# A change to a kernel

A Trainium2 kernel in raw Bass. Each change is traced through the code before it is run; then its result is given, and at the end why.

## The inputs

From the reference program:

~~~python
kernel_name = 'mk_seq_preln_d2_jaxref_r4_5c98be'
~~~

The reference program's inputs, by name, type and shape:

~~~text
L0_attn_x: float32 [8, 1024, 256]
L0_attn_Wq: float32 [256, 256]
L0_attn_Wk: float32 [256, 256]
L0_attn_Wv: float32 [256, 256]
L0_ffn_w_gate: float32 [704, 256]
L0_ffn_w_up: float32 [704, 256]
L0_ffn_w_down: float32 [256, 704]
L1_attn_Wq: float32 [256, 256]
L1_attn_bq: float32 [256]
L1_attn_Wk: float32 [256, 256]
L1_attn_bk: float32 [256]
L1_attn_Wv: float32 [256, 256]
L1_attn_bv: float32 [256]
L1_attn_Wo: float32 [256, 256]
L1_attn_bo: float32 [256]
L1_attn_proj: float32 [64, 16]
L1_attn_W1: float32 [1024, 256]
L1_attn_b1: float32 [1024]
L1_attn_W2: float32 [256, 1024]
L1_attn_b2: float32 [256]
L1_attn_g2: float32 [256]
L1_attn_be2: float32 [256]
L1_attn_g3: float32 [256]
L1_attn_be3: float32 [256]
L1_ffn_ln_gamma: float32 [256]
L1_ffn_ln_beta: float32 [256]
L1_ffn_fc1_q: int32 [256, 1024]
L1_ffn_fc1_scales: float32 [2, 1024]
L1_ffn_fc1_bias: float32 [1024]
L1_ffn_fc2_q: int32 [1024, 256]
L1_ffn_fc2_scales: float32 [8, 256]
L1_ffn_fc2_bias: float32 [256]
~~~

## The kernel

This version passes the check below. Parts that the changes do not touch are left out, as marked.

~~~python
from contextlib import ExitStack
import numpy as np
import concourse.bass as bass
from concourse import mybir
F32 = mybir.dt.float32
F32R = mybir.dt.float32r
I32 = mybir.dt.int32
ALU = mybir.AluOpType
ACT = mybir.ActivationFunctionType
AX = mybir.AxisListType
P = 128
B, S, D = 8, 1024, 256
KD = D // P
TB = S // P
T = B * TB
EPS = 1e-5
BANK = 512
MASKED = -1e30
class Tally:
    def __init__(self, eng, sem, per=0):
        self.eng, self.sem, self.per, self.base, self.n = eng, sem, per, 0, 0
    def turn(self, i):
        self.base, self.n = i * self.per, 0
    def add(self, instruction):
        instruction.then_inc(self.sem, 1)
        self.n += 1
    def wait(self):
        self.eng.wait_ge(self.sem, self.base + self.n)
    def close(self):
        assert self.n == self.per, (self.n, self.per)
# ... lines 31 to 34 left out
        self.ident = self.sbuf("ident", [P, P])
# ... lines 36 to 42 left out
    def sem(self, name):
        return self.ctx.enter_context(self.nc.semaphore(name))
# ... lines 45 to 69 left out
def split(dve, parts, value, step):
    hi, lo = parts
    step.add(dve.tensor_copy(hi, value))
    step.wait()
    step.add(dve.tensor_tensor(lo, value, hi.bitcast(F32), ALU.subtract))
def product(pe, out, lhsT, rhs, start=True, stop=True):
    pe.matmul(out, lhsT[0], rhs[0], start=start, stop=False)
    pe.matmul(out, lhsT[0], rhs[1], start=False, stop=False)
    return pe.matmul(out, lhsT[1], rhs[0], start=False, stop=stop)
def part(pair, *index):
    return tuple(a[index] for a in pair)
# ... lines 81 to 83 left out
    nc, ident = core.nc, core.ident
# ... lines 85 to 115 left out
        outer, core.ctx = core.ctx, ctx
        sbuf, psum, sem = core.sbuf, core.psum, core.sem
        x, ident = core.x, core.ident
# ... lines 119 to 134 left out
        ps_turn = [psum(f"a_ps_turn{s}", [P, BANK]) for s in range(2)]
# ... lines 136 to 138 left out
        ln_step = sem("a_ln_step")
# ... lines 140 to 144 left out
        proj_done = sem("a_proj_done")
# ... lines 146 to 151 left out
        out_done = sem("a_out_done")
# ... lines 153 to 155 left out
        before = [sum(banks[:i]) for i in range(TB + 1)]
# ... lines 157 to 175 left out
            def normalise(b):
                step.turn(b)
                moments.take(dve, step, [x[:, b * TB + j, :] for j in range(TB)])
                moments.combine(dve, step, var_eps[:, :], EPS).then_inc(var_ready, 1)
                dve.wait_ge(rstd_ready, b + 1)
                dve.wait_ge(xn_turned, 4 * b + 1)
                for j in range(TB):
                    dve.tensor_scalar(xn[:, j, :], x[:, b * TB + j, :], moments.mean[:, j:j + 1], rstd[:, j:j + 1],
                                      ALU.subtract, ALU.mult).then_inc(xn_ready, 1)
                step.close()
# ... lines 186 to 314 left out
        core.ctx = outer
# ... lines 316 to 318 left out
def pipeline(eng, turns, phases, unroll=2):
    depth = max(lag for lag, _ in phases)
    first = -(-(depth + 2) // unroll) * unroll
    end = turns - (turns - first) % unroll
    def alone(s):
        for lag, run in phases:
# ... lines 325 to 344 left out
    def __init__(self, core, name, n, slots=1):
# ... lines 346 to 374 left out
def fp4_layer(core, gate_dram, up_dram, down_dram):
    nc = core.nc
    with ExitStack() as ctx:
        outer, core.ctx = core.ctx, ctx
        sbuf, psum, sem = core.sbuf, core.psum, core.sem
        x, ident = core.x, core.ident
# ... lines 381 to 453 left out
        core.ctx = ctx
        N = T // G
        SLOTS = 3
# ... lines 457 to 472 left out
        core.ctx = outer
# ... lines 474 to 478 left out
        n_turned, n_hi, n_lo = sem("f_n_turned"), sem("f_n_hi"), sem("f_n_lo")
# ... lines 480 to 514 left out
            def statistics(t, s):
                stat_tally.turn(t)
                moments[s].take(dve, stat_tally, [x[:, G * t + j, :] for j in range(G)])
                moments[s].combine(dve, stat_tally, var_eps[:, s, :], EPS).then_inc(var_ready, 1)
                stat_tally.close()
            def normalise(t, s):
                n_tally.turn(t)
                dve.wait_ge(rstd_ready, t + 1)
                wait_count(dve, n_turned, t - SLOTS + 1)
                for j in range(G):
                    n_tally.add(dve.tensor_scalar(n_q[s][:, j * D:(j + 1) * D], x[:, G * t + j, :],
                                                  moments[s].mean[:, j:j + 1], rstd[:, s, j:j + 1], ALU.subtract, ALU.mult))
                n_tally.wait()
                n_fp4.scales(dve, n_tally, n_q[s][:, :], s)
                n_tally.wait()
                n_tally.close()
                dve.sem_inc(n_scaled, 1)
# ... lines 532 to 568 left out
        def _(act):
# ... lines 570 to 583 left out
            def high_h(j):
                def phase(t, s):
# ... lines 586 to 589 left out
                    act.activation(hi[0:FL, full:KF * P], ps_h[0:FL, full:KF * P], ACT.Copy).then_inc(h_hi, 1)
# ... lines 591 to 593 left out
        def _(pe):
            def turn_n(t, s):
# ... lines 596 to 602 left out
                mm.then_inc(n_turned, 1)
            def widen(j, which):
                w, ps, done, read = ((gate_w, ps_gate, gate_done, silu_ready), (up_w, ps_up, up_done, up_ready))[which]
# ... lines 606 to 626 left out
            def narrow(j):
                def phase(t, s):
# ... lines 629 to 631 left out
                    for c in range(KF):
                        rows = P if c < KF - 1 else FL
                        mm = product(pe, ps_down[:, j * D:(j + 1) * D], part(h_T[j], slice(0, rows), slice(c * P, (c + 1) * P)),
                                     part(down_w, slice(0, rows), c), start=(c == 0), stop=(c == KF - 1))
                    mm.then_inc(down_done, 1)
                return phase
            pipeline(pe, N, [(4, turn_n), (8, turn_h(0)), (5, widen(0, 0)), (5, widen(0, 1)), (8, turn_h(1)),
                             (5, widen(1, 0)), (5, widen(1, 1)), (8, narrow(0)), (8, narrow(1))], SLOTS)
        core.ctx = outer
HEADS, DH, M = 16, 16, 64
KEPS = 1e-4
PAIRS = HEADS // 2
VW = DH + 1
HC = HEADS // KD
def performer_attention(core, dram, attn_dram):
    nc = core.nc
    outer = core.ctx
    with ExitStack() as ctx:
        core.ctx = ctx
        sbuf, psum = core.sbuf, core.psum
        x, ident, mean, rstd = core.x, core.ident, core.mean, core.rstd
# ... lines 653 to 657 left out
        bias = {n: sbuf(f"p_b{n}", [P, KD]) for n in "kq"}
        bv = sbuf("p_bv", [P, D])
        square_sum = sbuf("p_square_sum", [P, KD, HEADS])
        keps = sbuf("p_keps", [P, P])
        ones = sbuf("p_ones", [HEADS, P])
        with ExitStack() as prep:
# ... lines 664 to 671 left out
            def _(sync):
# ... lines 673 to 675 left out
                for n in "kq":
                    sync.dma_start(bias[n][:, :], dram[f"p_b{n}"]).then_inc(loaded, 16)
                sync.dma_start(bv[:, :], dram["p_bv"].partition_broadcast(P)).then_inc(loaded, 16)
                sync.wait_ge(cleared, 1)
                for h in range(HC):
                    sync.dma_start(raw_proj[h * DH:(h + 1) * DH, h * M:(h + 1) * M], dram["p_projT"]).then_inc(loaded, 16)
            @block.gpsimd
            def _(pool):
                pool.memset(raw_proj[:, :], 0.0).then_inc(cleared, 1)
                pool.memset(keps[:, :], KEPS).then_inc(made, 1)
                pool.memset(ones[:, :], 1.0).then_inc(made, 1)
                pool.memset(square_sum[:, :, :], 0.0).then_inc(made, 1)
                pool.wait_ge(made, 3)
                for c in range(KD):
                    pool.memset(square_sum[:, c, c * HC:(c + 1) * HC], 0.5 * DH ** -0.5).then_inc(made, 1)
                pool.wait_ge(made, 3 + KD)
                for c in range(KD):
                    part_c = square_sum[:, c, c * HC:(c + 1) * HC]
                    pool.affine_select(out=part_c, in_=part_c, compare_op=ALU.is_ge, fill=0.0, base=0,
                                       pattern=[[-DH, HC]], channel_multiplier=1).then_inc(made, 1)
                    pool.wait_ge(made, 4 + KD + 2 * c)
                    pool.affine_select(out=part_c, in_=part_c, compare_op=ALU.is_ge, fill=0.0, base=DH - 1,
                                       pattern=[[DH, HC]], channel_multiplier=-1).then_inc(made, 1)
                pool.wait_ge(made, 3 + 3 * KD)
            @block.vector
            def _(dve):
                step = Tally(dve, w_step)
                dve.wait_ge(loaded, 16 * LOADS)
                for k, n in enumerate("kvq"):
                    split(dve, part(w[n], slice(None)), raw[:, k], step)
                step.add(dve.tensor_scalar(raw_proj[:, :], raw_proj[:, :], DH ** -0.25, None, ALU.mult))
                step.wait()
                split(dve, part(proj, slice(None)), raw_proj[:, :], step)
                step.wait()
        core.ctx = ctx
# ... lines 711 to 713 left out
        nT = pair("p_nT", [P, KD, S])
        kqT = pair("p_kqT", [P, KD, S])
        squares = sbuf("p_squares", [P, 2, KD, BANK])
        v = sbuf("p_v", [P, TB, HEADS, VW])
        halfsq_k, halfsq_q = (sbuf(f"p_halfsq_{e}", [P, TB, HEADS]) for e in "kq")
        kf = sbuf("p_kf", [P, TB, HEADS * M])
        kmax = sbuf("p_kmax", [P, TB, HEADS])
        kmax_all = sbuf("p_kmax_all", [P, HEADS])
        stab_col = sbuf("p_stab_col", [HEADS, 1])
        stab_diag = sbuf("p_stab_diag", [HEADS, HEADS])
        k_shift = sbuf("p_k_shift", [P, TB, HEADS])
        q_shift = sbuf("p_q_shift", [P, 2, HEADS])
        qf = [sbuf(f"p_qf{s}", [P, HEADS * M]) for s in range(2)]
        qfT = kf[:, :, :].rearrange("p t (k q) -> p t k q", k=PAIRS)
        ctx_pair = sbuf("p_ctx_pair", [P, PAIRS, 2 * VW])
        inv_den = sbuf("p_inv_den", [P, 2, HEADS])
        mixed = [sbuf(f"p_mixed{s}", [P, D]) for s in range(2)]
        mixedT = [sbuf(f"p_mixedT{s}", [P, KD * P]) for s in range(2)]
        attn = [sbuf(f"p_attn{s}", [P, 2, D]) for s in range(2)]
        ps_turn = psum("p_ps_turn", [P, 2 * BANK])
        ps_feat = [psum(f"p_ps_feat{s}", [P, 2 * BANK]) for s in range(2)]
        ps_a = psum("p_ps_a", [P, BANK])
        ps_b = psum("p_ps_b", [P, BANK])
# ... lines 737 to 743 stand in the diff
        proj_done = sem("p_proj_done")
        kq_hi, kq_lo, v_ready = sem("p_kq_hi"), sem("p_kq_lo"), sem("p_v_ready")
        halfsq_done, halfsq_copied = sem("p_halfsq_done"), sem("p_halfsq_copied")
        kf_done, kf_copied = sem("p_kf_done"), sem("p_kf_copied")
        kmax_ready, kmax_turned = sem("p_kmax_ready"), sem("p_kmax_turned")
        stab_ready, stab_spread, k_shift_ready = sem("p_stab_ready"), sem("p_stab_spread"), sem("p_k_shift_ready")
        k_shifted, k_exp = sem("p_k_shifted"), sem("p_k_exp")
        ctx_done, ctx_copied = sem("p_ctx_done"), sem("p_ctx_copied")
        qf_done, q_shifted, q_exp = sem("p_qf_done"), sem("p_q_shifted"), sem("p_q_exp")
        qf_turned, qfT_ready = sem("p_qf_turned"), sem("p_qfT_ready")
        out_done, mixed_ready = sem("p_out_done"), sem("p_mixed_ready")
        mixed_turned, mixedT_ready = sem("p_mixed_turned"), sem("p_mixedT_ready")
        attn_done = sem("p_attn_done")
        attn_copied = sem("p_attn_copied")
        attn_stored = [sem(f"p_attn_stored{s}") for s in range(2)]
        block = ctx.enter_context(nc.Block())
        @block.sync
        def _(sync):
            for s in range(2):
                sync.sem_inc(attn_stored[s], 1)
            with sync.Fori(0, B) as b:
                for g in range(TB // 2):
                    sync.wait_ge(attn_copied, b * TB + 2 * g + 3)
                    sync.dma_start(tiles_of(attn_dram)[:, bass.ds(b * TB + 2 * g, 2), :],
                                   attn[g % 2][:, :, :]).then_inc(attn_stored[g % 2], 16)
            for s in range(2):
                sync.wait_ge(attn_stored[s], 16 * B * TB // 4 + 1)
        @block.gpsimd
        def _(pool):
            with pool.Fori(0, B) as b:
                pool.wait_ge(var_ready, b + 1)
                pool.tensor_tensor(rstd[:, bass.ds(b * TB, TB)], var_eps[:, :], core.minus_half[:, :],
                                   ALU.pow).then_inc(rstd_ready, 1)
                pool.wait_ge(k_shift_ready, b + 1)
                for i in range(TB):
                    f = kf[:, i, :].rearrange("p (h m) -> p h m", h=HEADS)
# ... lines 780 to 1059 stand in the diff
GM = 4
NM = T // GM
RING = 4
BEHIND = 4
class Mlp:
    N, WIDE, Z = 1, 2, 3
    def __init__(self, core, name, func):
        def pair(n, shape):
            return tuple(core.sbuf(f"{name}_{n}_{e}", shape, F32R) for e in ("hi", "lo"))
        self.core, self.name, self.func, self.pair = core, name, func, pair
        self.w1, self.w2 = pair("w1", [P, KD, FM]), pair("w2", [P, FC, D])
        self.b1 = core.sbuf(f"{name}_b1", [P, FC])
        self.scale, self.shift = core.sbuf(f"{name}_scale", [P, KD]), core.sbuf(f"{name}_shift", [P, KD])
    def allocate(self, outer):
        core, name = self.core, self.name
        self.n = [core.sbuf(f"{name}_n{s}", [P, GM, D]) for s in range(2)]
        self.h = core.sbuf(f"{name}_h", [P, KD, BANK])
# ... lines 1077 to 1082 left out
        core.ctx = outer
        self.n_ready = core.sem(f"{name}_n_ready")
        self.n_turned = core.sem(f"{name}_n_turned")
# ... lines 1086 to 1093 left out
    def wait_z(self, eng, t):
        eng.wait_ge(self.z_added, FC * (t + 1))
    def tensor(self, pe):
        ident = self.core.ident
        def turn_n(t, s):
            pe.wait_ge(self.n_ready, t + 1)
            for c in range(KD):
                wait_count(pe, self.h_ready, KD * (t - 1) + c + 1)
                for j in range(GM):
                    mm = pe.transpose(self.ps_n[:, c * BANK + j * P:c * BANK + (j + 1) * P],
                                      self.n[s][:, j, c * P:(c + 1) * P], ident[:, :])
                mm.then_inc(self.n_turned, 1)
        def widen(f):
            def phase(t, s):
# ... lines 1108 to 1110 left out
                for c in range(KD):
                    mm = product(pe, self.ps_wide[f % 2][:, :], part(self.w1, slice(None), c, slice(f * P, (f + 1) * P)),
                                 part(self.h2[s], slice(None), c), start=(c == 0), stop=(c == KD - 1))
                mm.then_inc(self.wide_done, 1)
            return phase
        def narrow(f):
            def phase(t, s):
# ... lines 1118 to 1120 left out
                for j in range(GM):
                    hi, lo = part(self.a2, slice(None), f, slice(j * P, (j + 1) * P))
                    z = self.ps_z[s][:, j * D:(j + 1) * D]
                    for k, (a, w) in enumerate(((hi, self.w2[0]), (hi, self.w2[1]), (lo, self.w2[0]))):
                        mm = pe.matmul(z, a, w[:, f, :], start=(f == 0 and k == 0 and j % 2 == 0),
                                       stop=(f == FC - 1 and k == 2),
                                       skip_group_check=True)
# ... lines 1128 to 1136 left out
    def scalar(self, act):
        def scale_n(t, s):
            for c in range(KD):
                act.wait_ge(self.n_turned, KD * t + c + 1)
                wait_count(act, self.h_lo, KD * (t - 1) + c + 1)
                act.activation(self.h[:, c, :], self.ps_n[:, c * BANK:(c + 1) * BANK], ACT.Identity,
                               scale=self.scale[:, c:c + 1], bias=self.shift[:, c:c + 1]).then_inc(self.h_ready, 1)
        def activate(f):
            def phase(t, s):
                act.wait_ge(self.wide_done, FC * t + f + 1)
                wait_count(act, self.a_lo, FC * t + f + 1 - RING)
                act.activation(self.a[f % RING][:, :], self.ps_wide[f % 2][:, :], self.func,
                               bias=self.b1[:, f:f + 1])
                wait_count(act, self.z_added, FC * (t - 1) + f + 1)
                act.activation(self.a2[0][:, f, :], self.ps_wide[f % 2][:, :], self.func,
                               bias=self.b1[:, f:f + 1]).then_inc(self.a_ready, 1)
# ... lines 1153 to 1156 left out
    def split_h(self, dve):
        def phase(t, s):
            for c in range(KD):
                hi, lo = part(self.h2[s], slice(None), c)
# ... lines 1161 to 1164 left out
                dve.tensor_tensor(lo, self.h[:, c, :], hi.bitcast(F32), ALU.subtract).then_inc(self.h_lo, 1)
        return phase
    def split_a(self, dve, *chunks):
        def phase(t, s):
            for f in chunks:
                dve.wait_ge(self.a_ready, FC * t + f + 1)
                dve.tensor_tensor(self.a2[1][:, f, :], self.a[f % RING][:, :], self.a2[0][:, f, :].bitcast(F32),
                                  ALU.subtract).then_inc(self.a_lo, 1)
        return phase
def performer_mlp(core, dram, attn_dram):
    nc, outer = core.nc, core.ctx
    with ExitStack() as ctx:
        core.ctx = ctx
# ... lines 1178 to 1181 left out
        with ExitStack() as prep:
# ... lines 1183 to 1197 left out
            def _(dve):
# ... lines 1199 to 1203 left out
                step.wait()
        core.ctx = ctx
        attn = [sbuf(f"m_attn{s}", [P, GM, D]) for s in range(2)]
# ... lines 1207 to 1212 left out
        sem = core.sem
# ... lines 1214 to 1312 left out
        core.ctx = outer
# ... lines 1314 to 1316 left out
        core.ctx = ctx
# ... lines 1318 to 1348 left out
        core.ctx = ctx
# ... lines 1350 to 1354 left out
        sem = core.sem
# ... lines 1356 to 1383 left out
            def statistics(t, s):
                tally.turn(t)
                moments.take(dve, tally, [x[:, GM * t + j, :] for j in range(GM)])
                tally.add(moments.combine(dve, tally, var[:, 1, :], 0.0))
                tally.wait()
                tally.add(dve.tensor_scalar(var[:, 0, :], var[:, 1, :], EPS, None, ALU.add))
                tally.wait()
                dve.tensor_scalar(var[:, 1, :], var[:, 1, :], 1.0 + EPS, EPS * EPS, ALU.mult, ALU.add).then_inc(var_ready, 1)
            def normalise(t, s):
                tally.turn(t)
                tally.n = VARIANCE + 1
                dve.wait_ge(root_ready, t + 1)
                wait_count(dve, mlp.n_turned, KD * (t - 1))
                for j in range(GM):
                    tally.add(dve.tensor_scalar(mlp.n[s][:, j, :], x[:, GM * t + j, :], moments.mean[:, j:j + 1],
                                                root[:, 1, j:j + 1], ALU.subtract, ALU.mult))
                tally.wait()
                dve.sem_inc(mlp.n_ready, 1)
                tally.add(dve.scalar_tensor_tensor(shift[:, :], moments.mean[:, :], -1.0, root[:, 0, :], ALU.mult, ALU.mult))
                tally.add(dve.tensor_scalar(gain[:, :], root[:, 0, :], 1.0, None, ALU.add))
                tally.wait()
                tally.close()
                for j in range(GM):
                    dve.tensor_scalar(x[:, GM * t + j, :], x[:, GM * t + j, :], gain[:, j:j + 1], shift[:, j:j + 1],
                                      ALU.mult, ALU.add).then_inc(res_made, 1)
# ... lines 1409 to 1426 left out
        core.ctx = outer
# ... lines 1428 to 1453 left out
        core = Core(nc, ctx)
# ... lines 1455 to 1462 left out
            attn = nc.dram_tensor("attn", [B, S, D], F32).ap()
# ... lines 1464 to 1481 left out
~~~

## The check

Each version is built for the chip and then run in the instruction-level simulator with its race detector on. The run must end, and the outputs must be finite and agree with the reference within bounds. A version can fail by a data race, a semaphore race, a deadlock, NaN or inf, wrong values, a read of memory that it has not written, or a refusal by the build. The simulator fills memory that was never written with NaN and refuses most reads of bytes that still belong to an earlier tile.

## Change 1, to the kernel above

~~~diff
--- before.py
+++ after.py
@@ -737,7 +737,7 @@
         core.ctx = outer
         sem = core.sem
         ones_set = sem("p_ones_set")
-        ln_step, small_step = sem("p_ln_step"), sem("p_small_step")
+        ln_step, kmax_step, tail_step, out_step = sem("p_ln_step"), sem("p_kmax_step"), sem("p_tail_step"), sem("p_out_step")
         var_ready, rstd_ready, n_ready = sem("p_var_ready"), sem("p_rstd_ready"), sem("p_n_ready")
         n_turned = sem("p_n_turned")
         nT_hi, nT_lo = sem("p_nT_hi"), sem("p_nT_lo")
@@ -780,280 +780,328 @@
                     pool.wait_ge(kf_copied, b * TB + i + 1)
                     pool.tensor_tensor(f, f, k_shift[:, i, :].unsqueeze(2).broadcast_to([P, HEADS, M]),
                                        ALU.subtract).then_inc(k_shifted, 1)
+        SLOTS = TB + 2
+        FRONT = ["t0 t1", "t2 t3", "k0 k1", "k2 k3", "v0 v1 s0", "v2 v3 s1", "f0 f1", "f2 f3", "f4 f5", "f6 f7"]
+        def front_pieces(slot):
+            return [(e[0], int(e[1:])) for e in FRONT[slot].split()]
+        def bank_of(fill):
+            half, c = fill // 2, fill % 2
+            return (ps_feat[half][:, c * BANK:(c + 1) * BANK], slice(half * BANK, (half + 1) * BANK), c)
+        def run(tail, merged):
+            def loop(eng):
+                merged(None, 0)
+                with eng.Fori(0, B - 1) as b:
+                    tail(b, False)
+                    merged(b, b + 1)
+                tail(B - 1, True)
+                merged(B - 1, None)
+            return loop
         @block.vector
         def _(dve):
             ln = Tally(dve, ln_step, moments.steps)
-            small = Tally(dve, small_step, TB + 1 + 2 * TB + TB)
-            def normalise(b):
+            small_k = Tally(dve, kmax_step, TB)
+            small_t = Tally(dve, tail_step, 1 + 2 * TB)
+            small_o = Tally(dve, out_step, TB)
+            def statistics(b):
                 ln.turn(b)
                 moments.take(dve, ln, [x[:, b * TB + j, :] for j in range(TB)])
                 moments.combine(dve, ln, var_eps[:, :], EPS, mean=mean[:, bass.ds(b * TB, TB)]).then_inc(var_ready, 1)
+                ln.close()
+            def normalise(b, tiles, wait_turned):
                 dve.wait_ge(rstd_ready, b + 1)
-                dve.wait_ge(n_turned, 4 * b + 1)
-                for j in range(TB):
+                if wait_turned:
+                    dve.wait_ge(n_turned, 4 * b)
+                for j in tiles:
                     dve.tensor_scalar(n[:, j, :], x[:, b * TB + j, :], mean[:, bass.ds(b * TB + j, 1)],
                                       rstd[:, bass.ds(b * TB + j, 1)], ALU.subtract, ALU.mult).then_inc(n_ready, 1)
-                ln.close()
             def split_proj(b, k, fill):
-                half, c = fill // 2, fill % 2
-                cols = slice(half * BANK, (half + 1) * BANK)
+                bank, cols, c = bank_of(fill)
                 dve.wait_ge(kq_hi, b * 8 + 4 * k + fill + 1)
-                dve.scalar_tensor_tensor(kqT[1][:, c, cols], ps_feat[fill // 2][:, (fill % 2) * BANK:(fill % 2 + 1) * BANK],
-                                         bias["kq"[k]][:, c:c + 1], kqT[0][:, c, cols].bitcast(F32),
-                                         ALU.add, ALU.subtract).then_inc(kq_lo, 1)
-            def batch(b, last):
-                small.turn(b)
-                for fill in range(4):
-                    half, c = fill // 2, fill % 2
+                dve.scalar_tensor_tensor(kqT[1][:, c, cols], bank, bias["kq"[k]][:, c:c + 1],
+                                         kqT[0][:, c, cols].bitcast(F32), ALU.add, ALU.subtract).then_inc(kq_lo, 1)
+            def front(b, what, m):
+                if what == "t":
+                    half, c = m // 2, m % 2
                     cols = slice(half * BANK, (half + 1) * BANK)
-                    dve.wait_ge(nT_hi, b * 4 + fill + 1)
+                    dve.wait_ge(nT_hi, b * 4 + m + 1)
                     dve.tensor_tensor(nT[1][:, c, cols], ps_turn[:, c * BANK:(c + 1) * BANK],
                                       nT[0][:, c, cols].bitcast(F32), ALU.subtract).then_inc(nT_lo, 1)
-                for fill in range(4):
-                    split_proj(b, 0, fill)
-                for fill in range(4):
-                    dve.wait_ge(proj_done, b * 12 + 4 + fill + 1)
-                    src = ps_feat[fill // 2][:, (fill % 2) * BANK:(fill % 2 + 1) * BANK]
-                    dve.tensor_tensor(v[:, 2 * fill:2 * fill + 2, :, 0:DH],
-                                      src.rearrange("p (t h d) -> p t h d", t=2, h=HEADS),
+                elif what == "k":
+                    split_proj(b, 0, m)
+                elif what == "v":
+                    dve.wait_ge(proj_done, b * 12 + 4 + m + 1)
+                    dve.tensor_tensor(v[:, 2 * m:2 * m + 2, :, 0:DH],
+                                      bank_of(m)[0].rearrange("p (t h d) -> p t h d", t=2, h=HEADS),
                                       bv[:, :].rearrange("p (h d) -> p h d", h=HEADS).unsqueeze(1)
                                       .broadcast_to([P, 2, HEADS, DH]), ALU.add).then_inc(v_ready, 1)
-                dve.wait_ge(halfsq_done, b * 4 + 2)
-                dve.tensor_copy(halfsq_k[:, :, :].rearrange("p t h -> p (t h)"),
-                                ps_b[:, 0:TB * HEADS]).then_inc(halfsq_copied, 1)
-                for i in range(TB):
-                    dve.wait_ge(kf_copied, b * TB + i + 1)
-                    small.add(dve.tensor_reduce(kmax[:, i, :], kf[:, i, :].rearrange("p (h m) -> p h m", h=HEADS),
-                                                AX.X, ALU.max))
-                small.wait()
+                elif what == "s" and m == 1:
+                    dve.wait_ge(halfsq_done, b * 4 + 2)
+                    dve.tensor_copy(halfsq_k[:, :, :].rearrange("p t h -> p (t h)"),
+                                    ps_a[:, HEADS * VW:HEADS * VW + TB * HEADS]).then_inc(halfsq_copied, 1)
+                elif what == "f":
+                    dve.wait_ge(kf_copied, b * TB + m + 1)
+                    small_k.add(dve.tensor_reduce(kmax[:, m, :], kf[:, m, :].rearrange("p (h m) -> p h m", h=HEADS),
+                                                  AX.X, ALU.max))
+            def mix(b, i):
+                s = i % 2
+                o = ps_a[:, 0:HEADS * VW].rearrange("p (h w) -> p h w", h=HEADS)
+                dve.wait_ge(out_done, b * TB + i + 1)
+                small_o.add(dve.reciprocal(inv_den[:, s, :], o[:, :, DH]))
+                small_o.wait()
+                if i >= 2:
+                    dve.wait_ge(mixed_turned, b * TB + i - 1)
+                dve.tensor_tensor(mixed[s][:, :].rearrange("p (h d) -> p h d", h=HEADS), o[:, :, 0:DH],
+                                  inv_den[:, s, :].unsqueeze(2).broadcast_to([P, HEADS, DH]),
+                                  ALU.mult).then_inc(mixed_ready, 1)
+            def merged(b_out, b_front):
+                if b_out is not None:
+                    small_o.turn(b_out)
+                if b_front is not None:
+                    small_k.turn(b_front)
+                for i in range(SLOTS):
+                    if b_out is not None and i < TB:
+                        mix(b_out, i)
+                    if b_front is not None:
+                        for what, m in front_pieces(i):
+                            front(b_front, what, m)
+                if b_out is not None:
+                    small_o.close()
+                if b_front is not None:
+                    small_k.close()
+            def tail(b, last):
+                small_k.turn(b)
+                small_k.n = TB
+                small_k.wait()
+                small_t.turn(b)
                 dve.tensor_reduce(kmax_all[:, :], kmax[:, :, :].rearrange("p t h -> p h t"),
                                   AX.X, ALU.max).then_inc(kmax_ready, 1)
-                for fill in range(4):
-                    split_proj(b, 1, fill)
+                split_proj(b, 1, 0)
                 dve.wait_ge(kmax_turned, b + 1)
-                small.add(dve.tensor_reduce(stab_col[:, :], ps_b[0:HEADS, 0:P], AX.X, ALU.max))
-                small.wait()
+                small_t.add(dve.tensor_reduce(stab_col[:, :], ps_b[0:HEADS, 0:P], AX.X, ALU.max))
+                small_t.wait()
                 dve.tensor_scalar(stab_diag[:, :], ident[0:HEADS, 0:HEADS], stab_col[:, :], None,
                                   ALU.mult).then_inc(stab_ready, 1)
-                dve.wait_ge(halfsq_done, b * 4 + 4)
-                dve.tensor_copy(halfsq_q[:, :, :].rearrange("p t h -> p (t h)"),
-                                ps_a[:, 0:TB * HEADS]).then_inc(halfsq_copied, 1)
+                split_proj(b, 1, 1)
                 dve.wait_ge(stab_spread, b + 1)
                 dve.tensor_tensor(k_shift[:, :, :], halfsq_k[:, :, :],
                                   ps_b[:, 0:HEADS].unsqueeze(1).broadcast_to([P, TB, HEADS]),
                                   ALU.add).then_inc(k_shift_ready, 1)
+                split_proj(b, 1, 2)
+                split_proj(b, 1, 3)
+                dve.wait_ge(halfsq_done, b * 4 + 4)
+                dve.tensor_copy(halfsq_q[:, :, :].rearrange("p t h -> p (t h)"),
+                                ps_a[:, 0:TB * HEADS]).then_inc(halfsq_copied, 1)
                 dve.wait_ge(halfsq_copied, 2 * b + 2)
                 for i in range(TB):
                     s = i % 2
                     f = ps_feat[s][:, :].rearrange("p (h m) -> p h m", h=HEADS)
                     dve.wait_ge(qf_done, b * TB + i + 1)
-                    small.add(dve.tensor_reduce(q_shift[:, s, :], f, AX.X, ALU.max))
-                    small.wait()
-                    small.add(dve.tensor_tensor(q_shift[:, s, :], q_shift[:, s, :], halfsq_q[:, i, :], ALU.add))
-                    small.wait()
+                    small_t.add(dve.tensor_reduce(q_shift[:, s, :], f, AX.X, ALU.max))
+                    small_t.wait()
+                    small_t.add(dve.tensor_tensor(q_shift[:, s, :], q_shift[:, s, :], halfsq_q[:, i, :], ALU.add))
+                    small_t.wait()
                     if i >= 2:
                         dve.wait_ge(qf_turned, b * TB + i - 1)
                     dve.tensor_tensor(qf[s][:, :].rearrange("p (h m) -> p h m", h=HEADS), f,
                                       q_shift[:, s, :].unsqueeze(2).broadcast_to([P, HEADS, M]),
                                       ALU.subtract).then_inc(q_shifted, 1)
+                    if not last and i == 1:
+                        statistics(b + 1)
+                    if not last and i in (3, 4, 5, 6):
+                        normalise(b + 1, range(2 * i - 6, 2 * i - 4), i == 3)
+                small_t.close()
                 dve.wait_ge(ctx_done, b + 1)
                 for r in range(2):
                     rows = slice(r * M, (r + 1) * M)
                     dve.tensor_copy(ctx_pair[rows, :, r * VW:(r + 1) * VW],
                                     ps_a[rows, 0:PAIRS * 2 * VW].rearrange("p (k w) -> p k w", k=PAIRS)
                                     [:, :, r * VW:(r + 1) * VW]).then_inc(ctx_copied, 1)
-                if not last:
-                    normalise(b + 1)
-                for i in range(TB):
-                    s = i % 2
-                    o = ps_a[:, 0:HEADS * VW].rearrange("p (h w) -> p h w", h=HEADS)
-                    dve.wait_ge(out_done, b * TB + i + 1)
-                    dve.reciprocal(inv_den[:, s, :], o[:, :, DH]).then_inc(small_step, 1)
-                    small.n += 1
-                    small.wait()
-                    if i >= 2:
-                        dve.wait_ge(mixed_turned, b * TB + i - 1)
-                    dve.tensor_tensor(mixed[s][:, :].rearrange("p (h d) -> p h d", h=HEADS), o[:, :, 0:DH],
-                                      inv_den[:, s, :].unsqueeze(2).broadcast_to([P, HEADS, DH]),
-                                      ALU.mult).then_inc(mixed_ready, 1)
-                small.close()
             dve.memset(v[:, :, :, DH:VW], 1.0).then_inc(ones_set, 1)
             dve.memset(ctx_pair[:, :, :], 0.0).then_inc(ones_set, 1)
             dve.wait_ge(ones_set, 2)
-            normalise(0)
-            with dve.Fori(0, B - 1) as b:
-                batch(b, False)
-            batch(B - 1, True)
+            statistics(0)
+            normalise(0, range(TB), False)
+            run(tail, merged)(dve)
         @block.scalar
         def _(act):
             act.sem_inc(attn_copied, 1)
-            def project(b, k):
-                for fill in range(4):
-                    half, c = fill // 2, fill % 2
-                    cols = slice(half * BANK, (half + 1) * BANK)
-                    src = ps_feat[fill // 2][:, (fill % 2) * BANK:(fill % 2 + 1) * BANK]
-                    act.wait_ge(proj_done, b * 12 + 8 * k + fill + 1)
-                    act.activation(kqT[0][:, c, cols], src, ACT.Identity, bias=bias["kq"[k]][:, c:c + 1])
-                    act.activation(squares[:, half, c, :], src, ACT.Square,
-                                   bias=bias["kq"[k]][:, c:c + 1]).then_inc(kq_hi, 1)
-            with act.Fori(0, B) as b:
-                for fill in range(4):
-                    half, c = fill // 2, fill % 2
-                    act.wait_ge(n_turned, b * 4 + fill + 2)
+            def project(b, k, fill):
+                bank, cols, c = bank_of(fill)
+                act.wait_ge(proj_done, b * 12 + 8 * k + fill + 1)
+                act.activation(kqT[0][:, c, cols], bank, ACT.Identity, bias=bias["kq"[k]][:, c:c + 1])
+                act.activation(squares[:, fill // 2, c, :], bank, ACT.Square,
+                               bias=bias["kq"[k]][:, c:c + 1]).then_inc(kq_hi, 1)
+            def front(b, what, m):
+                if what == "t":
+                    half, c = m // 2, m % 2
+                    act.wait_ge(n_turned, b * 4 + m + 1)
                     act.activation(nT[0][:, c, half * BANK:(half + 1) * BANK], ps_turn[:, c * BANK:(c + 1) * BANK],
                                    ACT.Copy).then_inc(nT_hi, 1)
-                project(b, 0)
-                for i in range(TB):
-                    act.wait_ge(kf_done, b * TB + i + 1)
-                    act.activation(kf[:, i, :], ps_feat[i % 2][:, :], ACT.Copy).then_inc(kf_copied, 1)
-                project(b, 1)
-                for i in range(TB + 1):
+                elif what == "k":
+                    project(b, 0, m)
+                elif what == "f":
+                    act.wait_ge(kf_done, b * TB + m + 1)
+                    act.activation(kf[:, m, :], ps_feat[m % 2][:, :], ACT.Copy).then_inc(kf_copied, 1)
+            def merged(b_out, b_front):
+                for i in range(SLOTS):
+                    if b_front is not None:
+                        for what, m in front_pieces(i):
+                            front(b_front, what, m)
+                    if b_out is not None and 1 <= i <= TB:
+                        j = i - 1
+                        act.wait_ge(mixed_turned, b_out * TB + j + 1)
+                        if j >= 2:
+                            act.wait_ge(attn_done, b_out * TB + j - 1)
+                        act.activation(mixedT[j % 2][:, :], ps_b[:, D:D + KD * P], ACT.Copy).then_inc(mixedT_ready, 1)
+                    if b_out is not None and i >= 2:
+                        j = i - 2
+                        act.wait_ge(attn_done, b_out * TB + j + 1)
+                        if j % 2 == 0:
+                            act.wait_ge(attn_stored[(j // 2) % 2], (b_out * (TB // 4) + j // 4) * 16 + 1)
+                        act.activation(attn[(j // 2) % 2][:, j % 2, :], ps_b[:, 0:D], ACT.Copy).then_inc(attn_copied, 1)
+            def tail(b, last):
+                for fill in range(4):
+                    project(b, 1, fill)
+                for i in range(TB + 2):
                     if i < TB:
                         act.wait_ge(k_shifted, b * TB + i + 1)
                         act.activation(kf[:, i, :], kf[:, i, :], ACT.Exp).then_inc(k_exp, 1)
+                    if i >= 2:
+                        act.wait_ge(qf_turned, b * TB + i - 1)
+                        act.activation(kf[:, i - 2, :], ps_turn[:, :], ACT.Copy, bias=KEPS).then_inc(qfT_ready, 1)
+                    if i < TB:
                         act.wait_ge(q_shifted, b * TB + i + 1)
                         act.activation(qf[i % 2][:, :], qf[i % 2][:, :], ACT.Exp).then_inc(q_exp, 1)
-                    if i >= 1:
-                        act.wait_ge(qf_turned, b * TB + i)
-                        act.activation(kf[:, i - 1, :], ps_turn[:, :], ACT.Copy,
-                                       bias=KEPS).then_inc(qfT_ready, 1)
-                for i in range(TB):
-                    s = i % 2
-                    act.wait_ge(mixed_turned, b * TB + i + 1)
-                    if i >= 2:
-                        act.wait_ge(attn_done, b * TB + i - 1)
-                    act.activation(mixedT[s][:, :], ps_turn[:, s * BANK:s * BANK + KD * P], ACT.Copy).then_inc(mixedT_ready, 1)
-                    act.wait_ge(attn_done, b * TB + i + 1)
-                    if i % 2 == 0:
-                        act.wait_ge(attn_stored[(i // 2) % 2], (b * (TB // 4) + i // 4) * 16 + 1)
-                    act.activation(attn[(i // 2) % 2][:, i % 2, :], ps_b[:, 0:D], ACT.Copy).then_inc(attn_copied, 1)
+            run(tail, merged)(act)
         @block.tensor
         def _(pe):
-            def project(name):
-                for fill in range(4):
-                    half, c = fill // 2, fill % 2
-                    bank = ps_feat[fill // 2][:, (fill % 2) * BANK:(fill % 2 + 1) * BANK]
-                    for k in range(KD):
-                        mm = product(pe, bank, part(w[name], slice(None), k, slice(c * P, (c + 1) * P)),
-                                     part(nT, slice(None), k, slice(half * BANK, (half + 1) * BANK)),
-                                     start=(k == 0), stop=(k == KD - 1))
-                    mm.then_inc(proj_done, 1)
-            def half_squares(b, ps, k):
-                for half in range(2):
-                    pe.wait_ge(kq_hi, b * 8 + 4 * k + 2 * half + 2)
-                    for j in range(4):
-                        t = 4 * half + j
-                        for c in range(KD):
-                            mm = pe.matmul(ps[:, t * HEADS:(t + 1) * HEADS], squares[:, half, c, j * P:(j + 1) * P],
-                                           square_sum[:, c, :], start=(c == 0), stop=(c == KD - 1))
-                    mm.then_inc(halfsq_done, 1)
+            def project(name, fill):
+                bank, cols, c = bank_of(fill)
+                for k in range(KD):
+                    mm = product(pe, bank, part(w[name], slice(None), k, slice(c * P, (c + 1) * P)),
+                                 part(nT, slice(None), k, cols), start=(k == 0), stop=(k == KD - 1))
+                mm.then_inc(proj_done, 1)
+            def half_squares(b, ps, k, half):
+                pe.wait_ge(kq_hi, b * 8 + 4 * k + 2 * half + 2)
+                for j in range(4):
+                    t = 4 * half + j
+                    for c in range(KD):
+                        mm = pe.matmul(ps[:, t * HEADS:(t + 1) * HEADS], squares[:, half, c, j * P:(j + 1) * P],
+                                       square_sum[:, c, :], start=(c == 0), stop=(c == KD - 1))
+                mm.then_inc(halfsq_done, 1)
             def features(i):
                 for c in range(KD):
                     mm = product(pe, ps_feat[i % 2][:, c * BANK:(c + 1) * BANK],
                                  part(kqT, slice(None), c, slice(i * P, (i + 1) * P)), part(proj, slice(None)))
                 return mm
-            pe.sem_inc(n_turned, 1)
-            pe.wait_ge(ones_set, 2)
-            with pe.Fori(0, B) as b:
-                for fill in range(4):
-                    half, c = fill // 2, fill % 2
+            def front(b, what, m, first):
+                if what == "t":
+                    half, c = m // 2, m % 2
                     pe.wait_ge(n_ready, b * TB + 4 * half + 4)
-                    if fill >= 2:
-                        pe.wait_ge(nT_lo, b * 4 + fill - 1)
+                    if m >= 2:
+                        pe.wait_ge(nT_lo, b * 4 + m - 1)
+                    elif not first:
+                        pe.wait_ge(qfT_ready, b * TB)
                     for j in range(4):
                         mm = pe.transpose(ps_turn[:, c * BANK + j * P:c * BANK + (j + 1) * P],
                                           n[:, 4 * half + j, c * P:(c + 1) * P], ident[:, :])
                     mm.then_inc(n_turned, 1)
-                pe.wait_ge(nT_lo, b * 4 + 4)
-                project("k")
-                for fill in range(4):
-                    pe.wait_ge(kq_lo, b * 8 + fill + 1)
-                    bank = ps_feat[fill // 2][:, (fill % 2) * BANK:(fill % 2 + 1) * BANK]
+                elif what == "k":
+                    pe.wait_ge(nT_lo, b * 4 + 2 * (m // 2) + 2)
+                    project("k", m)
+                elif what == "v":
+                    pe.wait_ge(kq_lo, b * 8 + m + 1)
+                    bank = bank_of(m)[0]
                     for u in range(2):
-                        t = 2 * fill + u
+                        t = 2 * m + u
                         for k in range(KD):
                             mm = product(pe, bank[:, u * D:(u + 1) * D], part(nT, slice(None), k, slice(t * P, (t + 1) * P)),
                                          part(w["v"], slice(None), k), start=(k == 0), stop=(k == KD - 1))
                     mm.then_inc(proj_done, 1)
-                pe.wait_ge(attn_copied, b * TB + 1)
-                half_squares(b, ps_b, 0)
-                for i in range(TB):
-                    if i < 2:
-                        pe.wait_ge(v_ready, b * 4 + 2 * i + 2)
+                elif what == "s":
+                    half_squares(b, ps_a[:, HEADS * VW:HEADS * VW + TB * HEADS], 0, m)
+                elif what == "f":
+                    if m < 2:
+                        pe.wait_ge(v_ready, b * 4 + 2 * m + 2)
                     else:
-                        pe.wait_ge(kf_copied, b * TB + i - 1)
-                    features(i).then_inc(kf_done, 1)
-                for fill in range(4):
-                    if fill % 2 == 0:
-                        pe.wait_ge(kf_copied, b * TB + TB - 1 + fill // 2)
-                    half, c = fill // 2, fill % 2
-                    bank = ps_feat[fill // 2][:, (fill % 2) * BANK:(fill % 2 + 1) * BANK]
-                    for k in range(KD):
-                        mm = product(pe, bank, part(w["q"], slice(None), k, slice(c * P, (c + 1) * P)),
-                                     part(nT, slice(None), k, slice(half * BANK, (half + 1) * BANK)),
-                                     start=(k == 0), stop=(k == KD - 1))
-                    mm.then_inc(proj_done, 1)
-                pe.wait_ge(kmax_ready, b + 1)
-                pe.wait_ge(halfsq_copied, 2 * b + 1)
-                pe.transpose(ps_b[0:HEADS, 0:P], kmax_all[:, :], ident[:, :]).then_inc(kmax_turned, 1)
-                half_squares(b, ps_a, 1)
-                pe.wait_ge(stab_ready, b + 1)
-                pe.matmul(ps_b[:, 0:HEADS], ones[:, :], stab_diag[:, :], start=True, stop=True).then_inc(stab_spread, 1)
-                for i in range(TB + 1):
-                    if i < TB:
-                        if i < 2:
-                            pe.wait_ge(kq_lo, b * 8 + 6 + 2 * i if i == 0 else b * 8 + 8)
-                        else:
-                            pe.wait_ge(q_shifted, b * TB + i - 1)
-                        features(i).then_inc(qf_done, 1)
-                        pe.wait_ge(k_exp, b * TB + i + 1)
-                        if i == 0:
-                            pe.wait_ge(halfsq_copied, 2 * b + 2)
-                        vt = v[:, i].rearrange("p h w -> p (h w)")
-                        pe.matmul(ps_a[:, 0:HEADS * VW], keps[:, :], vt, start=(i == 0), stop=False,
-                                  skip_group_check=True)
-                        for k in range(PAIRS):
-                            mm = pe.matmul(ps_a[:, k * 2 * VW:(k + 1) * 2 * VW], kf[:, i, k * P:(k + 1) * P],
-                                           vt[:, k * 2 * VW:(k + 1) * 2 * VW], start=False, stop=(i == TB - 1),
-                                           skip_group_check=True)
-                        if i == TB - 1:
-                            mm.then_inc(ctx_done, 1)
-                    if i >= 1:
-                        pe.wait_ge(q_exp, b * TB + i)
-                        if i >= 2:
-                            pe.wait_ge(qfT_ready, b * TB + i - 1)
-                        for k in range(PAIRS):
-                            mm = pe.transpose(ps_turn[:, k * P:(k + 1) * P], qf[(i - 1) % 2][:, k * P:(k + 1) * P], ident[:, :])
-                        mm.then_inc(qf_turned, 1)
-                pe.wait_ge(ctx_copied, 2 * b + 2)
-                for i in range(TB + 2):
-                    if i < TB:
-                        pe.wait_ge(qfT_ready, b * TB + i + 1)
+                        pe.wait_ge(kf_copied, b * TB + m - 1)
+                    features(m).then_inc(kf_done, 1)
+            def merged(b_out, b_front):
+                if b_out is not None:
+                    pe.wait_ge(ctx_copied, 2 * b_out + 2)
+                for i in range(SLOTS):
+                    if b_out is not None and i < TB:
+                        pe.wait_ge(qfT_ready, b_out * TB + i + 1)
                         if i >= 1:
-                            pe.wait_ge(mixed_ready, b * TB + i)
+                            pe.wait_ge(mixed_ready, b_out * TB + i)
                         for k in range(PAIRS):
                             mm = pe.matmul(ps_a[:, k * 2 * VW:(k + 1) * 2 * VW], qfT[:, i, k, :], ctx_pair[:, k, :],
                                            start=True, stop=True)
                         mm.then_inc(out_done, 1)
-                    if 1 <= i <= TB:
+                    if b_front is not None:
+                        for what, m in front_pieces(i):
+                            front(b_front, what, m, b_out is None)
+                    if b_out is not None and 1 <= i <= TB:
                         j = i - 1
-                        pe.wait_ge(mixed_ready, b * TB + j + 1)
-                        if j < 2:
-                            pe.wait_ge(qfT_ready, b * TB + TB)
-                        else:
-                            pe.wait_ge(mixedT_ready, b * TB + j - 1)
+                        pe.wait_ge(mixed_ready, b_out * TB + j + 1)
+                        if j >= 1:
+                            pe.wait_ge(mixedT_ready, b_out * TB + j)
                         for c in range(KD):
-                            mm = pe.transpose(ps_turn[:, (j % 2) * BANK + c * P:(j % 2) * BANK + (c + 1) * P],
-                                              mixed[j % 2][:, c * P:(c + 1) * P], ident[:, :])
+                            mm = pe.transpose(ps_b[:, D + c * P:D + (c + 1) * P], mixed[j % 2][:, c * P:(c + 1) * P], ident[:, :])
                         mm.then_inc(mixed_turned, 1)
-                    if i >= 2:
+                    if b_out is not None and i >= 2:
                         j = i - 2
-                        pe.wait_ge(mixedT_ready, b * TB + j + 1)
-                        pe.wait_ge(attn_copied, b * TB + j + 1)
+                        pe.wait_ge(mixedT_ready, b_out * TB + j + 1)
+                        pe.wait_ge(attn_copied, b_out * TB + j + 1)
                         for c in range(KD):
                             mm = pe.matmul(ps_b[:, 0:D], mixedT[j % 2][:, c * P:(c + 1) * P], wo[:, c, :],
                                            start=(c == 0), stop=(c == KD - 1))
                         mm.then_inc(attn_done, 1)
+            def tail(b, last):
+                for fill in range(2):
+                    pe.wait_ge(kf_copied, b * TB + TB - 1)
+                    project("q", fill)
+                pe.wait_ge(kmax_ready, b + 1)
+                pe.wait_ge(attn_copied, b * TB + 1)
+                pe.transpose(ps_b[0:HEADS, 0:P], kmax_all[:, :], ident[:, :]).then_inc(kmax_turned, 1)
+                pe.wait_ge(kf_copied, b * TB + TB)
+                project("q", 2)
+                pe.wait_ge(stab_ready, b + 1)
+                pe.matmul(ps_b[:, 0:HEADS], ones[:, :], stab_diag[:, :], start=True, stop=True).then_inc(stab_spread, 1)
+                project("q", 3)
+                pe.wait_ge(halfsq_copied, 2 * b + 1)
+                for half in range(2):
+                    half_squares(b, ps_a, 1, half)
+                for i in range(TB + 2):
+                    if i < TB:
+                        if i < 2:
+                            pe.wait_ge(kq_lo, b * 8 + 8)
+                        else:
+                            pe.wait_ge(q_shifted, b * TB + i - 1)
+                        features(i).then_inc(qf_done, 1)
+                    if i >= 2:
+                        pe.wait_ge(q_exp, b * TB + i - 1)
+                        if i >= 3:
+                            pe.wait_ge(qfT_ready, b * TB + i - 2)
+                        for k in range(PAIRS):
+                            mm = pe.transpose(ps_turn[:, k * P:(k + 1) * P], qf[i % 2][:, k * P:(k + 1) * P], ident[:, :])
+                        mm.then_inc(qf_turned, 1)
+                    if 1 <= i <= TB:
+                        j = i - 1
+                        pe.wait_ge(k_exp, b * TB + j + 1)
+                        if j == 0:
+                            pe.wait_ge(halfsq_copied, 2 * b + 2)
+                        vt = v[:, j].rearrange("p h w -> p (h w)")
+                        pe.matmul(ps_a[:, 0:HEADS * VW], keps[:, :], vt, start=(j == 0), stop=False,
+                                  skip_group_check=True)
+                        for k in range(PAIRS):
+                            mm = pe.matmul(ps_a[:, k * 2 * VW:(k + 1) * 2 * VW], kf[:, j, k * P:(k + 1) * P],
+                                           vt[:, k * 2 * VW:(k + 1) * 2 * VW], start=False, stop=(j == TB - 1),
+                                           skip_group_check=True)
+                        if j == TB - 1:
+                            mm.then_inc(ctx_done, 1)
+            pe.wait_ge(ones_set, 2)
+            run(tail, merged)(pe)
         core.ctx = outer
 FM = 1024
 FC = FM // P
~~~

### Trace

1. The diff in order.
   - Semaphores: `p_small_step` becomes `p_kmax_step`, `p_tail_step`, `p_out_step`.
   - DVE, ACT and PE: the batch is cut into `merged` (output of batch b beside the front of b+1, 10 slots) and `tail`.
   - DVE: statistics and normalise move into the q loop. The initial increment of `n_turned` goes.
   - PSUM: k half squares go from `ps_b` to `ps_a[:, 272:400]`. `mixed` transposes go from the two banks of `ps_turn` to `ps_b[:, 256:512]`, beside attention output in `ps_b[:, 0:256]`.
   - Tail: q transposes lag by two, context matmuls by one.

2. Tallies. `small_k` gets f0..f7, which is 8 = TB. `small_t` gets 1 + 16, which is 1 + 2·TB. `small_o` gets 8. In the tail `small_k.turn(b); n = TB; wait` asks for 8b+8, exactly the reductions issued. `FRONT` has 10 entries and SLOTS is 10. The `close` calls hold.

3. `n_turned`: with no initial increment, ACT waits for 4b+m+1, the m-th transposition group. `normalise(b+1)` waits for 4(b+1) at i = 3, so all transposes of batch b have read `n`. Tiles are (0,1), (2,3), (4,5), (6,7). Batch 0 skips the wait, and nothing has read `n` yet. These counts agree.

4. Could `rstd_ready` deadlock? DVE at i = 3 wants b+2. Pool gets there after its eight `k_shifted` operations, which need `k_shift_ready` b+1 and `kf_copied`, both already issued. `var_ready` b+2 comes from i = 1. No cycle.

5. Does the alias `qfT` = `kf` survive? The tail copy of tile i-2 at ACT slot i waits for `qf_turned` 8b+i-1. PE makes it in slot i, after context tile i-2 in slot i-1. In merged, f0 and f1 come in slot 6 after out(0..6), f2 and f3 in slot 7 after out(7), f6 and f7 in slot 9. Every `kf` tile is read before it is overwritten.

6. `ps_turn` and `ps_feat`. t0 and t1 wait for `qfT_ready` 8(b+1), so the last q tile has been copied. t2 waits for `nT_lo` 4b+1, t3 for 4b+2. v m waits for `kq_lo` 8b+m+1, f0 for `v_ready` 4b+2, f1 for 4b+4, f2 for `kf_copied` 8b+1. q0 needs f6 copied (8b+7), q2 needs f7 (8b+8). The reuses named here are closed by those lines.

7. `halfsq_k`: PE now waits for `halfsq_copied` 2b+1 only after `stab_spread`, so is the DVE read in `k_shift` ordered? The copy sits in slot 5, and f0..f7 reductions follow it on DVE. `small_k.wait()` waits for their increments. The Trainium skill, in the PSUM page, calls VectorE's queue strict FIFO, so the finished reductions put the copy behind them.

8. `ps_a` by bytes: 16·17 = 272 columns, plus 8·16 = 128, ends at 400 of 512. Half squares have their own start per tile and end before another group opens, so clearing bits harms no open sum. By bank: in slot 5 PE issues s1. DVE does mix(5), then v2, v3, then reads `ps_a[:, 272:400]`. PE slot 6 waits for `mixed_ready` 8b+6, given by mix(5), before writing `ps_a[:, 0:272]`. `halfsq_copied` is not waited for there. The DVE read and the PE write of one bank can overlap, on disjoint columns.

9. `ps_b`, slot 3 of a merged batch (take b_out = 0). PE transposes tile 2 into columns 256:512 and increments `mixed_turned` to 3. It then waits for `mixedT_ready` ≥ 2 and `attn_copied` ≥ 2, which tile 1 of mixedT and tile 0 of attention satisfy, and issues attn(1) into columns 0:256. ACT slot 3 waits for `mixed_turned` ≥ 3 and reads columns 256:512 for mixedT(2). Does anything put that read after or before attn(1)? attn(1) follows the very increment that frees ACT, and its waits concern older tiles. Nothing orders them.

10. The other pair: ACT reads attn(1) from 0:256 once `attn_done` ≥ 2. PE slot 4 transposes tile 3 into 256:512, waiting for `mixed_ready` ≥ 4 and `mixedT_ready` ≥ 3. ACT made mixedT(2) before copying attn(1), so that count does not cover the copy. Again unordered. The same holds in the middle and at slot 8: transpose 7 waits for `mixedT_ready` 7 while attn(5) may still be read.

11. Do disjoint columns excuse this? The Trainium skill, in the PSUM page, says TensorE writes and ScalarE or VectorE accesses in the same bank and 32-partition quadrant collide even on disjoint columns. Both sides here use all 128 partitions. The removed code put mixed transposes in alternating `ps_turn` banks with attention in `ps_b`, which kept each pair apart.

12. Remaining waits: the tail transposition into `ps_b` waits for `attn_copied` 8b+1, every earlier copy. `mixed` is guarded by `mixed_turned` 8b+i-1 and `mixedT` by `attn_done` 8b+j-1. No circular wait appears in a slot: PE slot i needs only ACT and DVE slot i-1, or front work already fed.

13. Weighing: counts, aliases and values hold. The fault met first should be the unordered pair in `ps_b`, likely to overlap in time in the early output slots, with the `ps_a` read beside out(6) another. The forecast is a PSUM bank conflict; the doubt is whether the detector judges by bank or by bytes.

Verdict before the run: it fails with a data race (chance of passing: 35 in 100).

### Result

The version failed with a data race.

~~~text
PsumBankConflict: PSUM bank conflict (core 0): Activation READ(p_ps_b) and the earlier PE WRITE(p_ps_b) both use PSUM bank 7, partitions 0-31, and nothing orders them: the earlier instruction is PE instruction #4888 and engine Activation is only synchronized with PE instructions through #4886.
Prior Instruction I-6854 :  PE Matmult out=[dt.float32@p_ps_b_set:[[512, 128], [1, 256]]] in=[dt.float32@p_wo_set+256:[[512, 128], [1, 256]], dt.float32@p_mixedT0_set+128:[[256, 128], [1, 128]]] start_tensor_calc=False stop_tensor_calc=True tile_size=(128, 128) tile_position=(0, 0)  update:S[p_attn_done]++1
Current Instruction I-6088 : ACT Activation wait:S[p_mixed_turned]>=R[Activation_tmp_5995] out=[dt.float32@p_mixedT1_set:[[256, 128], [1, 256]]] in=[dt.float32@p_ps_b_set+256:[[512, 128], [1, 256]], 0, 1, 0] func=ActivationFunctionType.Copy  update:S[p_mixedT_ready]++1
~~~

## Trying a fix

Step 9 found it: `p_attn_done` #4888 is attn(i-2), the `p_mixed_turned` wait covers PE only through #4886, and bank 7 is `ps_b`. Steps 10 and 8 name the reverse pair and out(6); s0 and s1 beside `mix` lack the same order in `ps_a`.

~~~diff
--- before.py
+++ after.py
@@ -1020,5 +1020,9 @@
                     mm.then_inc(proj_done, 1)
                 elif what == "s":
+                    if not first:
+                        pe.wait_ge(mixed_ready, b * TB + m - 3)
                     half_squares(b, ps_a[:, HEADS * VW:HEADS * VW + TB * HEADS], 0, m)
+                    if m == 1:
+                        pe.wait_ge(halfsq_copied, 2 * b + 1)
                 elif what == "f":
                     if m < 2:
@@ -1047,4 +1051,6 @@
                         if j >= 1:
                             pe.wait_ge(mixedT_ready, b_out * TB + j)
+                        if j >= 2:
+                            pe.wait_ge(attn_copied, b_out * TB + j)
                         for c in range(KD):
                             mm = pe.transpose(ps_b[:, D + c * P:D + (c + 1) * P], mixed[j % 2][:, c * P:(c + 1) * P], ident[:, :])
@@ -1052,5 +1058,5 @@
                     if b_out is not None and i >= 2:
                         j = i - 2
-                        pe.wait_ge(mixedT_ready, b_out * TB + j + 1)
+                        pe.wait_ge(mixedT_ready, b_out * TB + min(j + 2, TB))
                         pe.wait_ge(attn_copied, b_out * TB + j + 1)
                         for c in range(KD):
~~~

In `ps_b`, attn(j) now follows the mixedT(j+1) read, and transpose j follows the copy of attn(j-2). In `ps_a`, s0 and s1 follow mix(4) and mix(5), and out(6) follows the half squares copy. The new risk is a circular wait: each count is met by ACT or DVE work fed by earlier PE instructions, so none appears. A left-out line or a second hidden fault remains the doubt. Chance of passing: 85 in 100.

The patched version passed the check.

The run bears out that the patched order clears the check; the patched version was not run on a chip. The patch cures the fault and keeps the merged slots and the shared `ps_b`, but gives up the overlap of attn(j) with the mixedT(j+1) read and of transpose j with the copy of attn(j-2). The `halfsq_copied` wait stands in slot 5, earlier than out(6) needs. The `ps_a` waits were not tested alone, so their need rests on the code.

## Why change 1 failed

The deciding rule is bank and partitions, as the message judges. The Trainium skill's PSUM page agrees: a TensorE write beside a ScalarE read of one bank and quadrant collides even on disjoint columns, raises an error and can return wrong data. Before the change, alternating `ps_turn` banks and a separate `ps_b` kept the pair apart. A chip would be harmed whenever the two overlap; not run.

The trace in hindsight. The forecast was right, and step 9 decided it. The message's parities fit the same pair one slot earlier, attn(0) against tile 1. The result settles step 13's doubt: the detector judges by bank, since the two column ranges are disjoint. Step 8's second fault, the DVE read of half squares beside out(6) in `ps_a`, is closed in the patched version by `pe.wait_ge(halfsq_copied, 2 * b + 1)` after s1. Step 8 missed its mirror, half squares s0 and s1 written while `mix` may read `ps_a`; the added `mixed_ready` wait in the "s" branch closes that.

To carry over. When a change packs two independently paced streams into disjoint columns of one PSUM bank, check every access of one stream against every access of the other that runs on a different engine of PE, ACT and DVE, reads against reads included, by bank and quadrant, and ask which wait covers that pair rather than an older tile.
